# Three attention layers with feed-forward, linear and hyperbolic stages over 2048 tokens

A Trainium2 kernel in raw Bass, and a series of changes to it. Each change is traced through the code, then its result is given.

The kernel runs a fixed `PROGRAM` of token stages and three attention layers over 2048 tokens, with a separate instruction stream for each engine and semaphores between them. Attention treats the 16 heads in four groups of four, and `plan` lays out one step list per pass that merges the row-maximum work (`max`, `neg`, `mtr`) with scores, value products (`pv`), saves and output transposes (`otr`). The tensor and vector engines both walk that list, counting slots with `ring`. In PSUM, banks 0 to 3 form two slots of two banks, banks 4 to 6 are a ring of scores and bank 7 collects the output. The rotary layer adds a second score term, which the tensor engine accumulates for most units and the vector engine adds from `ARK` for the units in `L.added`.

## The inputs

The reference program's inputs, by name, type and shape:

~~~text
L0_attn_a_x: float32 [1, 2048, 256]
L0_attn_a_Wq: float32 [256, 256]
L0_attn_a_Wk: float32 [256, 256]
L0_attn_a_Wv: float32 [256, 256]
L0_attn_a_Wo: float32 [256, 256]
L0_attn_b_Wq: float32 [256, 256]
L0_attn_b_Wk: float32 [256, 256]
L0_attn_b_Wv: float32 [256, 256]
L0_attn_b_Wo: float32 [256, 256]
L0_ffn_w_gate: float32 [1024, 256]
L0_ffn_w_up: float32 [1024, 256]
L0_ffn_w_down: float32 [256, 1024]
L1_attn_a_W_attn: float32 [256, 768]
L1_attn_a_W_proj: float32 [256, 256]
L1_attn_a_lambda_q1: float32 [256]
L1_attn_a_lambda_k1: float32 [256]
L1_attn_a_lambda_q2: float32 [256]
L1_attn_a_lambda_k2: float32 [256]
L1_attn_b_Wkv: float32 [256, 64]
L1_attn_b_Wkup: float32 [64, 256]
L1_attn_b_Wvup: float32 [64, 256]
L1_attn_b_Wq: float32 [256, 256]
L1_attn_b_Wqr: float32 [256, 64]
L1_attn_b_Wkr: float32 [64, 64]
L1_attn_b_Wo: float32 [256, 256]
L1_ffn_weight: float32 [256, 256]
L1_ffn_scale: float32 [256]
~~~

## The kernel

This version passes the check below. Parts that the changes do not touch are left out, as marked.

~~~python
from contextlib import ExitStack
import numpy as np
import concourse.bass as bass
from concourse import mybir
F32 = mybir.dt.float32
BF16 = mybir.dt.bfloat16
I32 = mybir.dt.int32
ALU = mybir.AluOpType
ACT = mybir.ActivationFunctionType
AX = mybir.AxisListType
P = 128
T, D, HID = 2048, 256, 1024
H, DH = 16, 16
NB = T // P
CH = 512
NC = T // CH
BPC = CH // P
KD = D // P
HG = 4
NG = H // HG
W1 = 1024
PARTS = 3
SROWS = 6 * DH
MROW = SROWS
KROWS = SROWS + PARTS
ROPE = 64
LATENT = 64
LN_EPS = 1e-5
EPS = 1e-7
LOWEST = -3.0e38
LAMBDA_INIT = 0.2
DIFF_SCALE = (D // H // 2) ** -0.5
MAX_NORM = 0.99
LAG = 2
SETS = 3
RING2 = 3
class Count:
    def __init__(self, base=0):
        self.base, self.k = base, 0
    def next(self):
        self.k += 1
        return self.base + self.k
class Layer:
    def __init__(self, name, causal, zeros, rope, sem):
        self.name, self.causal, self.zeros, self.rope = name, causal, zeros, rope
        self.units = []
# ... lines 47 to 92 left out
        self.chain = s("chain")
    def diagonal(self, u):
        kind, c, sb, off = self.units[u]
        return self.causal and kind == "s" and sb >= BPC * c
    def plan(self):
        width = lambda u: (CH - self.units[u][3]) / CH
        ones, chunk_end = [], {}
        for n, (j, tb, i, s0, w, diag) in enumerate(self.jobs):
            for x in range(0, w, CH):
                ones.append((min(CH, w - x) / CH, ("max", n, x // CH)))
            if n + 1 == len(self.jobs) or self.jobs[n + 1][1] // BPC > tb // BPC:
                c = tb // BPC
                ones += [(0.5, ("neg", c)), (4.0, ("mtr", c))]
                chunk_end[c] = sum(x[0] for x in ones)
        total = sum(x[0] for x in ones)
        twos = []
        for u in range(self.n_unit + LAG):
            if u < self.n_unit and self.units[u][0] != "m":
                r = 4 if self.rope and u not in self.added else 1
                twos += [(r * width(u), ("score", u, j)) for j in range(HG)]
            if u >= LAG:
                k = u - LAG
                twos.append((4.3 * width(k) if self.units[k][0] == "s" else 6.0, ("pv", k)))
        whole = sum(x[0] for x in twos)
        start, run = {}, 0.0
        for cost, step in twos:
            if step[0] == "score" and step[1] in self.chunk_first and step[2] == 0:
                start[self.chunk_first.index(step[1])] = run / whole
            run += cost
        lead = max(chunk_end[c] - start[c] * total for c in range(NC)) + MARGIN * total
        n_lead, run = 0, 0.0
        while run < lead:
            run += ones[n_lead][0]
            n_lead += 1
        slots = lambda k: sum(s[0] == "mtr" or (s[0] == "max" and s[2] == 0) for _, s in ones[:k])
        while slots(n_lead) % 2 or (ones[n_lead][1][0] == "max" and ones[n_lead][1][2] > 0) or ones[n_lead][1][0] == "mtr":
            n_lead += 1
        self.first = [s + (0,) for _, s in ones[:n_lead]]
        def merge(ahead):
            steps, late, run, given, at = [], [], 0.0, 0.0, 0
            for cost, step in twos:
                while at < len(ahead) and (given < run / whole * total or late):
                    if late and not (ahead[at][1][0] == "max" and ahead[at][1][2] > 0):
                        break
                    given += ahead[at][0]
                    steps.append(ahead[at][1])
                    at += 1
                if late and late[0][0] <= run:
                    steps.append(late.pop(0)[1])
                steps.append(step)
                run += cost
                if step[0] == "pv" and step[1] in self.chunk_last:
                    c = self.chunk_last.index(step[1])
                    steps.append(("save", c))
                    late.append((run + 6.0, ("otr", c)))
            steps += [s for _, s in ahead[at:]]
            return steps + [s for _, s in late]
        rest = [(x, s + (0,)) for x, s in ones[n_lead:]]
        self.stage = merge(rest + [(x, s + (1,)) for x, s in ones[:n_lead]])
        self.last = merge(rest)
KEPT = 8
AR_RING = 3
AR_OUT = 4
MARGIN = 0.04
CHAIN_NEG = 4
CHAIN_OUT = 1
def build(nc, a, out):
    nc.disable_value_cache = True
    ctx = ExitStack()
    with ctx:
        def sb(name, shape, dt=F32):
            return ctx.enter_context(nc.sbuf_tensor(name, shape, dt))
        def sem(name):
            return ctx.enter_context(nc.semaphore(name))
        X = sb("X", [P, NB, D])
        HT = sb("HT", [P, NC, KD, CH])
        ON = HT[:].rearrange("p c k t -> p (c k t)").rearrange("p (b d) -> p b d", d=D)
        VALL = sb("VALL", [P, NB, D])
        VG = sb("VG", [P, NB, HG, 2 * DH])
        QF = sb("QF", [P, 2 * HG * T // 2])
        KF = sb("KF", [P, 2 * HG * T // 2])
        QS = QF[:].bitcast(BF16)
        KS = KF[:].bitcast(BF16)
        PF = sb("PF", [P, SETS * HG * CH])
        PT = PF[:].rearrange("p (u j t) -> p u j t", u=SETS, j=HG)
        WA = sb("WA", [P, 6144])
        WB = sb("WB", [P, 4096])
        WC = sb("WC", [P, 3072])
        MASKS = sb("MASKS", [P, 2, W1], BF16)
        JUNK = sb("JUNK", [P, W1], BF16)
        OS = sb("OS", [P, CH])
        IDF = sb("IDF", [P, P])
        IDB = sb("IDB", [P, P], BF16)
        ONE = sb("ONE", [P, 1])
        ONESEL = sb("ONESEL", [P, P], BF16)
        MP = sb("MP", [P, 2, NC, HG, BPC])
        MX = sb("MX", [P, 2, HG, BPC])
        NM = sb("NM", [P, HG, PARTS, BPC], BF16)
        MR = sb("MR", [P, P], BF16)
        RZ = sb("RZ", [P, BPC, HG])
        ST = sb("ST", [P, BPC, 6])
        MV = sb("MV", [P, BPC, 2])
        NW = sb("NW", [P, 8, BPC])
        LAM = sb("LAM", [P, 8])
        QSC = sb("QSC", [P, 1])
        SEL = sb("SEL", [P, 2])
        PS = ctx.enter_context(nc.psum_tensor("PS", [P, 8 * CH], F32))
        bank = lambda b, n=CH, o=0: PS[:, b * CH + o:b * CH + o + n]
        GT = QF[:, 0:4096].rearrange("p (m t) -> p m t", t=CH)
        LNH = QF[:, 4096:6144].rearrange("p (x b d) -> p x b d", x=2, d=D)
        OT = QF[:, 6144:8192].rearrange("p (x k t) -> p x k t", x=2, k=KD)
        TH = PF[:, 0:1024].rearrange("p (x t) -> p x t", x=2)
        TA = PF[:, 1024:2048].rearrange("p (x t) -> p x t", x=2)
        Y2 = PF[:, 2048:3072].rearrange("p (b d) -> p b d", d=D)
        CUM = PF[:, 2048:4096].rearrange("p (x k t) -> p x k t", x=2, k=KD)
        CKV = PF[0:LATENT, 3072:4096].rearrange("p (x t) -> p x t", x=2)
        VH = PF[:, 4096:5120].rearrange("p (k t) -> p k t", k=KD)
        VS = PF[:, 5120:6144].rearrange("p (x t) -> p x t", x=2)
        STG = PF[:, 4096:5632].bitcast(BF16).rearrange("p (x i t) -> p x i t", x=2, i=PARTS)
        RA = QF[0:ROPE, 0:1024].rearrange("p (x t) -> p x t", x=2)
        COS = KF[0:ROPE, 0:T]
        SIN = KF[0:ROPE, T:2 * T]
        WGT = WA[:, 0:2048].rearrange("p (k m) -> p k m", k=KD)
        WUT = WA[:, 2048:4096].rearrange("p (k m) -> p k m", k=KD)
        WDT = WA[:, 4096:6144].rearrange("p (m d) -> p m d", d=D)
        sq = lambda w, o: w[:, o:o + KD * D].rearrange("p (k n) -> p k n", k=KD)
        W0 = {x: sq(WB, 512 * i) for i, x in enumerate(("q", "k", "v", "o"))}
        WL = {x: sq(WB, 2048 + 512 * i) for i, x in enumerate(("q", "k", "v", "o"))}
        WAT = WB[:, 0:1536].rearrange("p (k n) -> p k n", k=KD)
        W1A = {"q": sq(WB, 1536), "k": sq(WB, 2048), "v": WAT[:, :, 2 * D:3 * D], "o": sq(WB, 2560)}
        FG = WC[:, 0:2048].rearrange("p (b j d) -> p b j d", b=NB, j=HG)
        W2 = {"q": sq(WC, 0), "o": sq(WC, 512)}
        WN = sq(WC, 1024)
        SCALE = WC[:, 1536:1792]
        WKV = WC[:, 1792:1920].rearrange("p (k n) -> p k n", k=KD)
        WQR = [WC[:, 1920 + 128 * i:2048 + 128 * i].rearrange("p (k n) -> p k n", k=KD) for i in range(2)]
        WKR = [WC[0:LATENT, 2176 + 64 * i:2240 + 64 * i] for i in range(2)]
        WKUP = WC[0:LATENT, 2304:2560]
        WVUP = WC[0:LATENT, 2560:2816]
        RS = WA[:, 0:5120].bitcast(BF16).rearrange("p (i t) -> p i t", t=T)
        AR = [WA[:, 5120:6144], WC[:, 1792:2816], MASKS[:].rearrange("p i s -> p (i s)").bitcast(F32)]
        ARK = WB[:, 0:KEPT * CH].rearrange("p (n t) -> p n t", n=KEPT)
        ARS = PF[:, 0:AR_OUT * W1].rearrange("p (n s) -> p n s", n=AR_OUT)
        ROPE_Q, ROPE_K = (0, 1, 2), (3, 3, 4)
        NAT = {"gate": QF[:, 0:2048].rearrange("p (m d) -> p m d", d=D),
               "up": QF[:, 2048:4096].rearrange("p (m d) -> p m d", d=D),
               "down": QF[:, 6144:8192].rearrange("p (r m) -> p r m", r=KD)}
        NATL = {x: PF[:, 512 * i:512 * (i + 1)].rearrange("p (e d) -> p e d", e=KD) for i, x in enumerate(("q", "k", "v", "o"))}
        LV = PF[:, 3072:4096].rearrange("p (i d) -> p i d", d=D)
        L0 = Layer("a", True, True, False, sem)
        L1 = Layer("b", False, False, False, sem)
        L2 = Layer("c", True, False, True, sem)
        scr = {(L.name, w): nc.dram_tensor(f"parts_{L.name}_{w}", (PARTS, D, T), BF16, kind="Internal").ap()
               for L in (L0, L1, L2) for w in "qk"}
        scr_ar = nc.dram_tensor("rope_scores", (NB, P, T), F32, kind="Internal").ap()
        scr_r = {w: nc.dram_tensor(f"rope_parts_{w}", (PARTS, ROPE, T), BF16, kind="Internal").ap() for w in "qk"}
        x_in = sem("x_in")
        x_ins = [x_in] + [sem(f"x_in{c}") for c in range(1, NC)]
# ... lines 251 to 255 left out
        rope_tab_in = sem("rope_tab_in")
        const_ready = sem("const_ready")
        gp = sem("gp")
        d_ready, d_free = sem("d_ready"), sem("d_free")
        a_ready, a_free = sem("a_ready"), sem("a_free")
        tanh_ready = sem("tanh_ready")
        v_used = sem("v_used")
        norm_ready = sem("norm_ready")
        split_ready = sem("split_ready")
        parts_ready = sem("parts_ready")
        parts_out = [sem("parts_out0"), sem("parts_out1")]
        n2_ready, n2_tanh = sem("n2_ready"), sem("n2_tanh")
        lam_dots, lam_exp, lam_done = sem("lam_dots"), sem("lam_exp"), sem("lam_done")
        perm_done = sem("perm_done")
        l1w_free = sem("l1w_free")
        out_dma = sem("out_dma")
        vc = sem("vc")
        x_done = sem("x_done")
        ar_out = [sem(f"ar_out{i}") for i in range(AR_OUT)]
        ar_in = [sem(f"ar_in{i}") for i in range(AR_RING)]
        att = {"A": L0, "B": L1, "C": L2}
        def each(*kinds):
            return [(k, c) for k in kinds for c in range(NC)]
        PROGRAM = [("in", each("in", "p0")), ("A", None), ("", each("o0", "ffn", "lin", "ffn", "p1")), ("B", None),
                   ("", each("o1", "hyp", "p2", "ar")), ("C", None), ("", each("o2", "hypout"))]
        HAS_NORM = {"in", "o0", "ffn", "lin", "o1", "hyp", "o2"}
        OUTW = {"o0": W0["o"], "o1": W1A["o"], "o2": W2["o"], "lin": WL["o"]}
        PROJ = {"p0": (L0, W0, T ** -0.5), "p1": (L1, W1A, None), "p2": (L2, W2, (DH + ROPE) ** -0.5)}
        N_TRANSPOSED = 16
        BANKS = {"in": (0, 0), "p0": (4, 2), "p1": (4, 2), "p2": (8, 3), "o0": (2, 2), "o1": (2, 2), "o2": (2, 2),
                 "ffn": (18, 0), "lin": (6, 2), "hyp": (2, 0), "hypout": (2, 0)}
        ar_banks = lambda c: (BPC * (c + 1), sum(L2.units[u][1] == c for u in L2.added))
        D_COUNT, A_COUNT, HT_AT = {}, {}, []
# ... lines 289 to 303 left out
        L_KEY = {"a": "A", "b": "B", "c": "C"}
        block = ctx.enter_context(nc.Block())
        STACK_DMAS = 16 * 12
        ROW_DMAS = 16 * HG
        PARTS_ORDER = [("q", 0), ("q", 1), ("k", 0), ("k", 1)]
        N_CONST = 8
        passed = {n: sem(f"passed_{n}") for n in ("sp", "pool", "dve")}
        def settled(name, engine):
            engine.sem_inc(passed[name], 1)
        @block.sync
        def _(sp):
# ... lines 315 to 323 left out
            for x in ("q", "k", "v", "o"):
                sp.dma_start(NATL[x], km(a["L0b_" + x])).then_inc(w_nat_in, 16)
            for i, x in enumerate(("lq1", "lk1", "lq2", "lk2")):
                sp.dma_start(LV[:, i, :], a[x].partition_broadcast(P)).then_inc(lam_in, 16)
            sp.dma_start(SEL[:], a["rows"]).then_inc(lam_in, 16)
            parts = Count()
            def parts_to_dram(dst, rows):
                n = parts.next() - 1
                sp.wait_ge(parts_ready, n + 1)
                sp.dma_start(dst, STG[0:rows, n % 2, :, :]).then_inc(parts_out[n % 2], 16)
            def project(kind, c):
                L = PROJ[kind][0]
                t = slice(c * CH, (c + 1) * CH)
                for w, e in PARTS_ORDER:
                    parts_to_dram(scr[L.name, w][:, e * P:(e + 1) * P, t].rearrange("i f t -> f i t"), P)
                if L.rope:
                    for w in "qk":
                        parts_to_dram(scr_r[w][:, :, t].rearrange("i f t -> f i t"), ROPE)
            def load_stacks(L, group, parity):
                def rows(w, i):
                    x = scr[L.name, w][i, bass.ds(group * (HG * DH), HG * DH), :]
                    return x.rearrange("(j d) t -> d j t", d=DH)
                for dst, w, order in ((QS, "q", (0, 0, 0, 1, 1, 2)), (KS, "k", (0, 1, 2, 0, 1, 0))):
                    for n, i in enumerate(order):
                        x = dst[n * DH:(n + 1) * DH, bass.ds(parity * (HG * T), HG * T)]
                        sp.dma_start(x.rearrange("d (j t) -> d j t", j=HG), rows(w, i)).then_inc(L.stack_in, 16)
            def max_rows(L, parity, c, ring):
                sp.wait_ge(L.slot_free, ring)
                settled("sp", sp)
                n = PARTS * BPC
                for j in range(HG):
                    dst = QS[MROW:KROWS, bass.ds(parity * (HG * T) + (j * T + c * CH), CH)]
                    sp.dma_start(dst.rearrange("i (n t) -> i n t", t=P), MR[j * n:(j + 1) * n, :]).then_inc(L.max_rows_in, 16)
            def ar_load(L, n):
                tb, i, s0, w = L.tiles[n]
                sp.dma_start(AR[n % AR_RING][:, 0:w], scr_ar[tb, :, s0:s0 + w]).then_inc(ar_in[n % AR_RING], 16)
            def rows_of(L, steps, group, base, more=True):
                ring = 0
                for step in steps:
# ... lines 363 to 372 left out
            def parts_in_dram():
                for i in range(2):
                    sp.wait_ge(parts_out[i], 16 * ((parts.k + 1 - i) // 2))
            def rope_tiles(L, c, d0):
                if c == 0:
                    parts_in_dram()
                    rq, rk = scr_r["q"], scr_r["k"]
                    for i, (top, bottom) in enumerate(((rq[0], rq[0]), (rq[1], rq[1]), (rq[0], rq[2]), (rk[0], rk[1]), (rk[2], rk[0]))):
                        sp.dma_start(RS[0:ROPE, i, :], top).then_inc(L.rope_in, 16)
                        sp.dma_start(RS[ROPE:P, i, :], bottom).then_inc(L.rope_in, 16)
                    load_stacks(L, 0, 0)
                for n, (tb, i, s0, w) in enumerate(L.tiles):
                    if tb // BPC == c:
                        d0 += (w + CH - 1) // CH
                        sp.wait_ge(d_free, d0)
                        sp.dma_start(scr_ar[tb, :, s0:s0 + w], ARS[:, n % AR_OUT, 0:w]).then_inc(ar_out[n % AR_OUT], 16)
            def attention(L):
                if not L.rope:
# ... lines 391 to 394 left out
                if L.rope:
                    for i in range(AR_OUT):
                        sp.wait_ge(ar_out[i], 16 * len(L.tiles[i::AR_OUT]))
                    for n in range(AR_RING):
                        ar_load(L, n)
# ... lines 400 to 409 left out
            for kind, steps in PROGRAM:
# ... lines 411 to 427 left out
                for k, c, d0, a0 in steps:
# ... lines 429 to 432 left out
                    if (k, c) == ("p2", 0):
                        sp.wait_ge(L1.pv_done, NG * L1.n_unit)
                        sp.dma_start(COS, a["cos"]).then_inc(rope_tab_in, 16)
                        sp.dma_start(SIN, a["sin"]).then_inc(rope_tab_in, 16)
                    if k in PROJ:
                        project(k, c)
# ... lines 439 to 446 left out
        def _(pool):
            g_ = nc.gpsimd
            order = Count()
            def link(ins):
                ins.then_inc(gp, 1)
                pool.wait_ge(gp, order.next())
            consts = Count()
            def constant(ins):
                ins.then_inc(const_ready, 1)
                pool.wait_ge(const_ready, consts.next())
# ... lines 457 to 471 left out
            def split(rows):
                n = parts.next() - 1
                pool.wait_ge(split_ready, n + 1)
                link(g_.tensor_copy(STG[0:rows, n % 2, 1, :], TA[0:rows, n % 2, :]))
                g_.tensor_tensor(STG[0:rows, n % 2, 2, :], TA[0:rows, n % 2, :], STG[0:rows, n % 2, 1, :], ALU.subtract)\
                    .then_inc(parts_ready, 1)
            def stage(L, g):
# ... lines 479 to 484 left out
                for step in L.stage:
# ... lines 486 to 489 left out
                    if L.diagonal(u):
                        tile = PT[:, u % SETS, j, off:off + P]
                        pool.wait_ge(L.exp_done, g * L.n_exp + (L.exp_no[u] + j + 1))
                        settled("pool", pool)
                        g_.affine_select(out=tile, in_=tile, compare_op=ALU.is_ge, fill=0.0, base=0,
                                         pattern=[[1, P]], channel_multiplier=-1).then_inc(L.mask_done, 1)
                    if kind == "e":
# ... lines 497 to 502 left out
                        if m >= SETS and j == 0:
                            pool.wait_ge(L.pv_done, g * L.n_unit + (m - SETS + 1))
                        pool.wait_ge(L.exp_done, g * L.n_exp + (L.exp_no[u] + j + 1))
                        settled("pool", pool)
                        v = lambda s: PT[:, s, j, :].rearrange("p (b t) -> p b t", t=P)
# ... lines 508 to 510 left out
            for kind, steps in PROGRAM:
                if steps is None:
                    L = att[kind]
# ... lines 514 to 535 left out
        def _(pe):
            mm = nc.tensor.matmul
            nd, na = Count(), Count()
            def d_bank():
                n = nd.next() - 1
                if n >= 4:
                    pe.wait_ge(d_free, n - 3)
                return n % 4
            def a_bank():
                n = na.next() - 1
                if n >= 4:
                    pe.wait_ge(a_free, n - 3)
                return 4 + n % 4
            def over_k(dst, left, right, n=KD):
                for k in range(n):
                    ins = mm(dst, left(k), right(k), start=k == 0, stop=k == n - 1)
                return ins
            def rope_product(dst, left, l0, m, right, r0, n, start=True):
                for r in range(3):
                    ins = mm(dst, RS[:, left[r], l0:l0 + m], RS[:, right[r], r0:r0 + n], start=start and r == 0, stop=r == 2)
                return ins
# ... lines 557 to 575 left out
            def norm_transposes(n):
                pe.wait_ge(norm_ready, n + 1)
                for k in range(KD):
                    b = a_bank()
                    for i in range(BPC):
                        ins = nc.tensor.transpose(bank(b, P, i * P), LNH[:, n % 2, i, k * P:(k + 1) * P], IDF[:])
                    ins.then_inc(a_ready, 1)
            def token_major(left, right, n_k, ring, ready, wide=2):
                for h in range(BPC // 2):
                    b = ring()
                    for i in range(2):
                        ins = over_k(bank(b, D, i * D), lambda k: left(k, 2 * h + i), right, n_k)
                    ins.then_inc(ready, 1)
            def main(k, c, d0, a0):
# ... lines 590 to 593 left out
                if k in ("p0", "p1"):
                    L, W, _ = PROJ[k]
# ... lines 596 to 603 left out
                if k == "p2":
                    L, W, _ = PROJ[k]
# ... lines 606 to 612 left out
                    for e in range(KD):
                        b = d_bank()
                        mm(bank(b), WKUP[:, e * P:(e + 1) * P], CKV[:, c % 2, :], start=True, stop=True).then_inc(d_ready, 1)
                    for i in range(2):
                        b = d_bank()
                        over_k(bank(b)[0:ROPE], lambda kk: WQR[i][:, kk, :], ht).then_inc(d_ready, 1)
                    for i in range(2):
                        b = d_bank()
                        mm(bank(b)[0:ROPE], WKR[i], CKV[:, c % 2, :], start=True, stop=True).then_inc(d_ready, 1)
                    token_major(lambda kk, i: CKV[:, c % 2, blk(i)], lambda kk: WVUP, 1, a_bank, a_ready)
                if k in ("o0", "o1", "o2"):
# ... lines 624 to 650 left out
                if k == "ar":
                    if c == 0:
                        pe.wait_ge(L2.rope_in, 16 * 10)
                    for tb, i, s0, w in L2.tiles:
                        if tb // BPC != c:
                            continue
                        for x in range(s0, s0 + w, CH):
                            b, width = d_bank(), min(CH, s0 + w - x)
                            rope_product(bank(b, width), ROPE_Q, tb * P, P, ROPE_K, x, width).then_inc(d_ready, 1)
                    for u in L2.added:
                        if L2.units[u][1] == c:
                            rope_product(bank(a_bank()), ROPE_K, L2.units[u][2] * P, P, ROPE_Q, c * CH, CH).then_inc(a_ready, 1)
                if k in ("hyp", "hypout"):
                    token_major(lambda kk, i: HT[:, c, kk, blk(i)], lambda kk: WN[:, kk, :], KD, d_bank, d_ready)
            def max_piece(L, n, x, slot, off):
                j, tb, i, s0, w, diag = L.jobs[n]
                s0, width = s0 + x * CH, min(CH, w - x * CH)
                ins = mm(bank(slot + x, width), QS[0:SROWS, off + j * T + tb * P:off + j * T + (tb + 1) * P],
                         KS[0:SROWS, off + j * T + s0:off + j * T + s0 + width], start=True, stop=True)
                if (x + 1) * CH >= w:
                    ins.then_inc(L.slot_ready, 1)
            def attention_steps(L, steps, group, base):
                ring = Count(base)
                for step in steps:
                    if step[0] in ("mtr", "otr") or (step[0] == "max" and step[2] == 0):
                        n = ring.next()
                        if n > 2:
                            pe.wait_ge(L.slot_free, n - 2)
                        slot = (n - 1) % 2 * 2
                    if step[0] == "max":
                        _, job, x, nxt = step
                        if job == 0 and x == 0:
                            pe.wait_ge(L.stack_in, (group + nxt + 1) * STACK_DMAS)
                        max_piece(L, job, x, slot, (group + nxt) % 2 * HG * T)
                    if step[0] == "mtr":
                        pe.wait_ge(L.neg_ready, (group + step[2]) * NC + step[1] + 1)
                        dst = bank(slot).bitcast(BF16)[0:PARTS * HG * BPC, 0:P]
                        nc.tensor.transpose(dst, NM[:].rearrange("p j i n -> p (j i n)"), IDB[:]).then_inc(L.slot_ready, 1)
                    if step[0] == "otr":
                        pe.wait_ge(L.out_saved, group * NC + (step[1] + 1))
                        for i in range(BPC):
                            ins = nc.tensor.transpose(bank(slot, P, i * P), OS[:, i * P:(i + 1) * P], IDF[:])
                        ins.then_inc(L.slot_ready, 1)
                    if step[0] == "score":
                        _, u, j = step
                        kind, c, sb_, off = L.units[u]
                        off2 = group % 2 * HG * T + j * T
                        if u in L.chunk_first and j == 0:
                            pe.wait_ge(L.max_rows_in, (group * NC + c + 1) * ROW_DMAS)
                        n = L.exp_no[u] + j
                        if n >= RING2:
                            pe.wait_ge(L.exp_done, group * L.n_exp + (n - RING2 + 1))
                        q = QS[0:KROWS, off2 + c * CH + off:off2 + (c + 1) * CH]
                        dst = bank(4 + n % RING2, CH - off)
                        if kind == "e":
                            ins = mm(dst, ONESEL[0:KROWS, :], q, start=True, stop=True)
                        else:
                            k = KS[0:KROWS, off2 + sb_ * P:off2 + (sb_ + 1) * P]
                            rope = L.rope and u not in L.added
                            ins = mm(dst, k, q, start=True, stop=not rope)
                            if rope:
                                ins = rope_product(dst, ROPE_K, sb_ * P, P, ROPE_Q, c * CH + off, CH - off, start=False)
                        ins.then_inc(L.score_ready, 1)
                    if step[0] == "pv":
                        u = step[1]
                        kind, c, sb_, off = L.units[u]
                        first, last = u == 0 or u - 1 in L.chunk_last, u in L.chunk_last
                        if first and c == 0:
                            pe.wait_ge(L.v_ready, group * 4 + 1)
                        if kind == "s" and sb_ % 4 == 0 and c == (sb_ // 4 if L.causal else 0):
                            pe.wait_ge(L.v_ready, group * 4 + (sb_ // 4 + 1))
                        if kind == "e" and c == 0:
                            pe.wait_ge(L.suffix_ready, (group + 1) * (NB - 1))
                        if first and c > 0:
                            pe.wait_ge(L.out_saved, group * NC + c)
                        if kind == "m" or L.diagonal(u):
                            pe.wait_ge(L.mask_done, group * L.n_mask + (L.mask_no[u] + HG))
                        else:
                            pe.wait_ge(L.exp_done, group * L.n_exp + (L.exp_no[u] + HG))
                        pieces = [(off, CH)] if kind == "s" else [(i * P, (i + 1) * P) for i in range(BPC)]
                        for i, (t0, t1) in enumerate(pieces):
                            for j in range(HG):
                                V = VG[:, sb_, j, :] if kind == "s" else (FG if kind == "e" else VG)[:, BPC * c + i, j, :]
                                ins = mm(PS[32 * j:32 * j + 2 * DH, 7 * CH + t0:7 * CH + t1], V, PT[:, u % SETS, j, t0:t1],
                                         start=first, stop=last, tile_position=(0, 32 * j), skip_group_check=True)
                        ins.then_inc(L.pv_done, 1)
            def attention(L):
                pe.wait_ge(d_free, D_COUNT[L_KEY[L.name]])
                pe.wait_ge(a_free, A_COUNT[L_KEY[L.name]])
                pe.wait_ge(const_ready, N_CONST)
                attention_steps(L, L.first, 0, 0)
                for g in range(NG - 1):
                    attention_steps(L, L.stage, g, g * L.r_stage + L.r_first)
                g = NG - 1
                attention_steps(L, L.last, g, g * L.r_stage + L.r_first)
                pe.wait_ge(L.slot_free, NG * L.r_stage)
                pe.wait_ge(L.out_saved, NG * NC)
            pe.wait_ge(const_ready, 1)
            weight_transposes()
            norms = Count()
# ... lines 751 to 766 left out
        def _(act):
# ... lines 768 to 770 left out
            def take(dst, src_of, scale=1.0, rows=P):
                n = na.next() - 1
                act.wait_ge(a_ready, n + 1)
                src = src_of(4 + n % 4)
                if scale == 1.0:
                    return sc.copy(dst, src)
                return sc.mul(dst, src, scale)
            def weight_copies():
                for w in (WGT, WUT):
                    for k in range(KD):
                        for m in range(2):
                            take(w[:, k, m * CH:(m + 1) * CH], bank).then_inc(a_free, 1)
                for m in range(4):
                    take(WDT[:, 2 * m:2 * m + 2, :], lambda b: bank(b).rearrange("p (m d) -> p m d", d=D)).then_inc(a_free, 1)
                for w in ("q", "k", "v", "o"):
                    take(WL[w], lambda b: bank(b).rearrange("p (k e) -> p k e", k=KD)).then_inc(a_free, 1)
            def main(k, c, d0, a0):
# ... lines 788 to 793 left out
                if k in ("o0", "o1", "o2"):
                    for kk in range(KD):
                        take(OT[:, c % 2, kk, :], bank, 1.0 - LAMBDA_INIT if k == "o1" else 1.0).then_inc(a_free, 1)
                if k == "p2":
                    take(CKV[:, c % 2, :], lambda b: bank(b)[0:LATENT]).then_inc(a_free, 1)
# ... lines 799 to 817 left out
            def norm_copies(c):
                for k in range(KD):
                    take(HT[:, c, k, :], bank).then_inc(a_free, 1)
# ... lines 821 to 824 left out
            for kind, steps in PROGRAM:
                if steps is None:
                    L = att[kind]
                    if L.rope:
                        for i in range(AR_OUT):
                            act.wait_ge(ar_out[i], 16 * len(L.tiles[i::AR_OUT]))
                    with act.Fori(0, NG) as g:
                        for u in L.exps:
                            for j in range(HG):
                                n = L.exp_no[u] + j
                                off = L.units[u][3]
                                if u in L.added:
                                    act.wait_ge(L.rope_added, g * (HG * len(L.added)) + (HG * L.added[u] + j + 1))
                                else:
                                    act.wait_ge(L.score_ready, g * L.n_exp + (n + 1))
                                if j == 0 and u >= SETS:
                                    act.wait_ge(L.pv_done, g * L.n_unit + (u - SETS + 1))
                                if j == 0 and u >= SETS and L.units[u - SETS][0] == "e":
                                    act.wait_ge(L.mask_done, g * L.n_mask + (L.mask_no[u - SETS + 1] + HG))
                                sc.activation(PT[:, u % SETS, j, off:CH], bank(4 + n % RING2, CH - off), ACT.Exp).then_inc(L.exp_done, 1)
                    continue
                pending = None
# ... lines 847 to 852 left out
        def _(dve):
# ... lines 854 to 857 left out
            def link(*ins):
                for i in ins:
                    i.then_inc(vc, 1)
                    order.k += 1
                dve.wait_ge(vc, order.k)
            def bank_in():
                n = nd.next() - 1
                dve.wait_ge(d_ready, n + 1)
                return n % 4
            def rsqrt(dst, src, tmp):
                link(v.tensor_scalar(dst.bitcast(I32), src.bitcast(I32), 1, None, ALU.logical_shift_right))
                link(v.tensor_scalar(dst.bitcast(I32), dst.bitcast(I32), -1.0, float(0x5F3759DF), ALU.mult, ALU.add))
                for _ in range(4):
                    link(v.scalar_tensor_tensor(out=tmp, in0=dst, scalar=-0.5, in1=src, op0=ALU.mult, op1=ALU.mult))
                    link(v.tensor_tensor(tmp, tmp, dst, ALU.mult))
                    link(v.scalar_tensor_tensor(out=dst, in0=tmp, scalar=1.5, in1=dst, op0=ALU.add, op1=ALU.mult))
# ... lines 874 to 886 left out
            def residual(c):
                for h in range(2):
                    b = bank_in()
                    x = X[:, BPC * c + 2 * h:BPC * c + 2 * h + 2, :]
                    ins = v.tensor_tensor(x, bank(b).rearrange("p (b d) -> p b d", d=D), x, ALU.add)
                    ins.then_inc(d_free, 1)
                    order_x(ins)
            def order_x(ins):
                dve.wait_ge(d_free, nd.k)
            def parts(rows, n):
                if n >= 2:
                    dve.wait_ge(parts_out[n % 2], 16 * (n // 2))
                link(v.tensor_copy(STG[0:rows, n % 2, 0, :], TH[0:rows, n % 2, :]))
                v.tensor_tensor(TA[0:rows, n % 2, :], TH[0:rows, n % 2, :], STG[0:rows, n % 2, 0, :], ALU.subtract)\
                    .then_inc(split_ready, 1)
            def main(k, c, d0, a0):
# ... lines 903 to 979 left out
                if k in ("hyp", "hypout"):
# ... lines 981 to 990 left out
                    link(v.tensor_tensor(NW[:, 3, :], NW[:, 0, :], NW[:, 1, :], ALU.mult))
                    v.tensor_scalar(NW[:, 4, :], NW[:, 3, :], EPS, None, ALU.max).then_inc(n2_ready, 1)
                    dve.wait_ge(n2_ready, c_n2.next())
                    link(v.tensor_scalar(NW[:, 6, :], NW[:, 4, :], EPS, None, ALU.add))
# ... lines 995 to 1012 left out
            def attention_steps(L, steps, group, base, chain_base):
                ring, chain = Count(base), Count(chain_base)
                def clink(ins):
                    ins.then_inc(L.chain, 1)
                    dve.wait_ge(L.chain, chain.next())
                for step in steps:
# ... lines 1019 to 1023 left out
                    if step[0] == "max" and (step[2] + 1) * CH >= L.jobs[step[1]][4]:
# ... lines 1025 to 1028 left out
                        if L.rope:
# ... lines 1030 to 1032 left out
                            if j == 0:
                                dve.wait_ge(ar_in[a % AR_RING], 16 * ((group + step[3]) * (len(L.tiles) // AR_RING) + a // AR_RING + 1))
                            ins = v.tensor_tensor_reduce(out=JUNK[:, 0:w], in0=src, in1=AR[a % AR_RING][:, 0:w], scale=1.0,
                                                         scalar=LOWEST, op0=ALU.add, op1=ALU.max, accum_out=dst)
                        elif diag:
                            if n > 1:
                                dve.wait_ge(L.slot_free, n - 1)
                            low = 0.0 if L.zeros and tb < NB - 1 else LOWEST
                            ins = v.tensor_tensor_reduce(out=JUNK[:, 0:w], in0=src, in1=MASKS[:, 0 if L.zeros else 1, W1 - w:W1],
                                                         scale=1.0, scalar=low, op0=ALU.mult if L.zeros else ALU.add, op1=ALU.max,
                                                         accum_out=dst)
                        else:
                            ins = v.reduce_max(dst, src, AX.X)
                        ins.then_inc(L.slot_free, 1)
                    if step[0] == "score" and step[1] in L.added:
                        _, u, j = step
                        e = L.exp_no[u] + j
                        dve.wait_ge(L.score_ready, group * L.n_exp + e + 1)
                        b = bank(4 + e % RING2)
                        v.tensor_tensor(b, b, ARK[:, L.added[u], :], ALU.add).then_inc(L.rope_added, 1)
                    if step[0] == "neg":
                        c = step[1]
                        dve.wait_ge(L.slot_free, base + ring.k)
                        clink(v.tensor_tensor(MX[:, 0], MP[:, 0, c], MP[:, 1, c], ALU.max))
                        clink(v.tensor_scalar(NM[:, :, 0], MX[:, 0], -1.0, None, ALU.mult))
                        clink(v.scalar_tensor_tensor(out=MX[:, 1], in0=MX[:, 0], scalar=-1.0, in1=NM[:, :, 0],
                                                     op0=ALU.mult, op1=ALU.subtract))
                        clink(v.tensor_copy(NM[:, :, 1], MX[:, 1]))
                        v.tensor_tensor(NM[:, :, 2], MX[:, 1], NM[:, :, 1], ALU.subtract).then_inc(L.neg_ready, 1)
                    if step[0] == "mtr":
                        count = (group + step[2]) * NC + step[1]
                        if count > 0:
                            dve.wait_ge(L.max_rows_in, count * ROW_DMAS)
                        rows = PARTS * HG * BPC
                        v.tensor_copy(MR[0:rows, :], bank(slot).bitcast(BF16)[0:rows, 0:P]).then_inc(L.slot_free, 1)
                    if step[0] == "save":
                        dve.wait_ge(L.pv_done, group * L.n_unit + (L.chunk_last[step[1]] + 1))
                        v.tensor_copy(OS[:], bank(7)).then_inc(L.out_saved, 1)
                    if step[0] == "otr":
# ... lines 1072 to 1078 left out
            def lambdas():
                dve.wait_ge(lam_in, 16 * 5)
                link(*[v.tensor_tensor_reduce(out=JUNK[:, i * D:(i + 1) * D], in0=LV[:, 2 * i, :], in1=LV[:, 2 * i + 1, :], scale=1.0, scalar=0.0,
                                              op0=ALU.mult, op1=ALU.add, accum_out=LAM[:, i:i + 1]) for i in range(2)])
                v.tensor_copy(LAM[:, 4:6], LAM[:, 0:2]).then_inc(lam_dots, 1)
                dve.wait_ge(lam_exp, 1)
                link(v.tensor_tensor(LAM[:, 6:7], LAM[:, 2:3], LAM[:, 3:4], ALU.subtract))
                link(v.tensor_scalar(LAM[:, 6:7], LAM[:, 6:7], LAMBDA_INIT, -DIFF_SCALE, ALU.add, ALU.mult))
                link(v.tensor_scalar(LAM[:, 7:8], SEL[:, 0:1], DIFF_SCALE, None, ALU.mult))
                v.scalar_tensor_tensor(out=QSC[:], in0=SEL[:, 1:2], scalar=LAM[:, 6:7], in1=LAM[:, 7:8], op0=ALU.mult,
                                       op1=ALU.add).then_inc(lam_done, 1)
            def attention(L):
                link(v.memset(MP[:], LOWEST))
                if L.rope:
                    dve.wait_ge(a_free, A_COUNT[L_KEY[L.name]])
                attention_steps(L, L.first, 0, 0, 0)
                for g in range(NG - 1):
                    attention_steps(L, L.stage, g, g * L.r_stage + L.r_first, g * L.chain_stage + L.chain_first)
                g = NG - 1
                attention_steps(L, L.last, g, g * L.r_stage + L.r_first, g * L.chain_stage + L.chain_first)
# ... lines 1099 to 1112 left out
_NAMES = {"x": "L0_attn_a_x", "L0a_q": "L0_attn_a_Wq", "L0a_k": "L0_attn_a_Wk", "L0a_v": "L0_attn_a_Wv", "L0a_o": "L0_attn_a_Wo",
# ... lines 1114 to 1119 left out
def _shape_constants():
    inv = (1.0 / np.power(np.float32(10000.0), np.arange(0, ROPE, 2, dtype=np.float32) / np.float32(ROPE))).astype(np.float32)
    angle = np.outer(inv, np.arange(T, dtype=np.float32)).astype(np.float32)
    cos, sin = np.cos(angle).astype(np.float32), np.sin(angle).astype(np.float32)
    first = (np.arange(P) % DH < DH // 2).astype(np.float32)
    return {"cos": np.concatenate([cos, cos]), "sin": np.concatenate([-sin, sin]), "rows": np.stack([first, 1 - first], 1)}
def kernel(**inputs):
    import concourse.bacc as bacc
    from concourse.bass_utils import run_bass_kernel_spmd
    nc = bacc.Bacc("TRN2", target_bir_lowering=False, num_devices=1)
    given = {k: np.ascontiguousarray(inputs[n]) for k, n in _NAMES.items()}
    given.update(_shape_constants())
    arrays = {f"in_{k}": np.ascontiguousarray(x) for k, x in given.items()}
    aps = {k: nc.dram_tensor(f"in_{k}", x.shape, mybir.dt.from_np(x.dtype), kind="ExternalInput").ap() for k, x in given.items()}
    out = nc.dram_tensor("out_0", (1, T, D), F32, kind="ExternalOutput").ap()
    build(nc, aps, out)
    return run_bass_kernel_spmd(nc, [arrays], core_ids=[0]).results[0]["out_0"]
~~~

## The check

Each version is built for the chip and then run in the instruction-level simulator with its race detector on. The run must end, and the outputs must be finite and agree with the reference within bounds. A version can fail by a data race (a PSUM bank conflict among them), a semaphore race, a deadlock, NaN or inf, wrong values, a read of memory that it has not written, or a refusal by the build. The simulator fills memory that was never written with NaN and refuses most reads of bytes that still belong to an earlier tile.

## Change 1, to the kernel above

~~~diff
--- before.py
+++ after.py
@@ -108,7 +108,9 @@
         twos = []
         for u in range(self.n_unit + LAG):
             if u < self.n_unit and self.units[u][0] != "m":
-                r = 4 if self.rope and u not in self.added else 1
+                r = 4 if self.rope else 1
+                if u in self.added:
+                    r = 0.2
                 twos += [(r * width(u), ("score", u, j)) for j in range(HG)]
             if u >= LAG:
                 k = u - LAG
@@ -131,7 +133,7 @@
         def merge(ahead):
             steps, late, run, given, at = [], [], 0.0, 0.0, 0
             for cost, step in twos:
-                while at < len(ahead) and (given < run / whole * total or late):
+                while at < len(ahead) and (given < (run + cost / 2) / whole * total or late):
                     if late and not (ahead[at][1][0] == "max" and ahead[at][1][2] > 0):
                         break
                     given += ahead[at][0]
~~~

The change makes the planning cost of a score on a unit in `L.added` 0.2 and has `merge` pace the `ahead` steps by the middle of each score or pv step. Two things are to be checked: whether every `("mtr", c)` still precedes the first score of chunk c that waits on `max_rows_in`, and whether the new order leaves no circular wait among `slot_free`, `rope_added` and `exp_done`.

`start[c]` is `run / whole` at chunk c's first score, and `merge` walks the same `twos`, so both see the 0.2. `L.first` carries at least `chunk_end[c] - start[c] * total + MARGIN * total`. At that score the pacing loop has given at least `start[c] * total`, and `cost / 2` only raises this. Together they pass `chunk_end[c]`, so `("mtr", c)` is listed. `late` does not block it: with `LAG = 2`, the pv closing chunk c - 1 follows chunk c's first score, and two full-width pv steps at 4.3 use up the hold of 6.0 before chunk c + 1.

The tensor and vector engines walk one list. Slot n waits for `slot_free` at n - 2, freed at an earlier entry. Score n waits for exponentials through n - 3. An added score's exponential waits for `rope_added`, given at that score's own entry after `score_ready`, and unit u's exponential waits for the pv of u - 3, listed before u's scores. Each of these waits points to an earlier entry or, for `rope_added`, to the score's own entry, so no circle closes among them. On the vector engine an added score between two pieces sets `e` and leaves `n` alone; on the tensor engine a score does set `n`, but `slot` was fixed at piece 0.

Verdict: it passes the check.

Result: the version passed the check.

## Change 2, on top of change 1

~~~diff
--- before.py
+++ after.py
@@ -133,7 +133,7 @@
         def merge(ahead):
             steps, late, run, given, at = [], [], 0.0, 0.0, 0
             for cost, step in twos:
-                while at < len(ahead) and (given < (run + cost / 2) / whole * total or late):
+                while at < len(ahead) and (given < run / whole * total or late):
                     if late and not (ahead[at][1][0] == "max" and ahead[at][1][2] > 0):
                         break
                     given += ahead[at][0]
~~~

The change returns the pacing test in `merge` to `run` instead of `run + cost / 2`, keeping the 0.2 cost for units in `L.added`. Two things are to be checked: whether `lead` with `MARGIN` still puts every `("mtr", c)` ahead of chunk c's first score, including while `late` holds `ahead` back, and whether no `("otr", c)` takes a slot between two pieces of one `max` job.

With `late` empty, the pacing loop ends only when `given` has reached `run / whole * total` or `ahead` is used up. At chunk c's first score `run / whole` equals `start[c]`, since both loops add the same costs, 0.2 included. Adding the `lead` already in `L.first` gives at least `chunk_end[c]` plus 0.04 of `total`, so `("mtr", c)` stands earlier. The hold opens after the pv that closes chunk c - 1, which `LAG = 2` puts behind the scores of chunk c's second unit. It lasts 6.0, and two full-width pv steps make 8.6, so the loop has caught up before chunk c + 1 starts.

An `otr` is appended by `late.pop(0)`, which stands after the pacing loop in each pass. While `late` is filled, the `or late` term keeps that loop going regardless of pace, and it breaks only where the next entry is not a `max` piece with index above 0. An open job is therefore finished first and none is begun until the pop. At the tail, `ahead[at:]` precedes what remains of `late`. The tensor engine's `slot` stays the job's own.

Verdict: it passes the check.

Result: the version passed the check.

## Change 3, to the kernel above

~~~diff
--- before.py
+++ after.py
@@ -666,7 +666,11 @@
                 j, tb, i, s0, w, diag = L.jobs[n]
                 s0, width = s0 + x * CH, min(CH, w - x * CH)
                 ins = mm(bank(slot + x, width), QS[0:SROWS, off + j * T + tb * P:off + j * T + (tb + 1) * P],
-                         KS[0:SROWS, off + j * T + s0:off + j * T + s0 + width], start=True, stop=True)
+                         KS[0:SROWS, off + j * T + s0:off + j * T + s0 + width], start=True, stop=not L.rope)
+                if L.rope:
+                    for r in range(3):
+                        ins = mm(bank(slot + x, width), RS[:, ROPE_Q[r], tb * P:(tb + 1) * P],
+                                 RS[:, ROPE_K[r], s0:s0 + width], start=False, stop=r == 2)
                 if (x + 1) * CH >= w:
                     ins.then_inc(L.slot_ready, 1)
             def attention_steps(L, steps, group, base):
@@ -706,10 +710,11 @@
                             ins = mm(dst, ONESEL[0:KROWS, :], q, start=True, stop=True)
                         else:
                             k = KS[0:KROWS, off2 + sb_ * P:off2 + (sb_ + 1) * P]
-                            rope = L.rope and u not in L.added
-                            ins = mm(dst, k, q, start=True, stop=not rope)
-                            if rope:
-                                ins = rope_product(dst, ROPE_K, sb_ * P, P, ROPE_Q, c * CH + off, CH - off, start=False)
+                            ins = mm(dst, k, q, start=True, stop=not L.rope)
+                            if L.rope:
+                                for r in range(3):
+                                    ins = mm(dst, RS[:, ROPE_K[r], sb_ * P:(sb_ + 1) * P],
+                                             RS[:, ROPE_Q[r], c * CH + off:(c + 1) * CH], start=False, stop=r == 2)
                         ins.then_inc(L.score_ready, 1)
                     if step[0] == "pv":
                         u = step[1]
@@ -738,6 +743,8 @@
                 pe.wait_ge(d_free, D_COUNT[L_KEY[L.name]])
                 pe.wait_ge(a_free, A_COUNT[L_KEY[L.name]])
                 pe.wait_ge(const_ready, N_CONST)
+                if L.rope:
+                    pe.wait_ge(L.rope_in, 16 * 10)
                 attention_steps(L, L.first, 0, 0)
                 for g in range(NG - 1):
                     attention_steps(L, L.stage, g, g * L.r_stage + L.r_first)
~~~

The change has the tensor engine accumulate the three `RS` products into every rope-layer `max_piece` and every rope-layer key score, after a wait on `rope_in`. Two things are to be checked: whether each score of a unit in `L.added` receives the rope term exactly once, counting the vector add of `ARK`, and whether each maximum in `MP` does so, counting the `AR` operand.

In the "ar" stage the tensor engine forms, for each u in `L2.added`, `rope_product` of `ROPE_K` at the key block and `ROPE_Q` at `c * CH`; `ARK` keeps these. The vector engine still runs `v.tensor_tensor(b, b, ARK[:, L.added[u], :], ALU.add)` on such a score, and the exponential waits for its `rope_added`. The new loop accumulates the same three products into the same bank for every key unit, added ones included. An added score is therefore q·k plus twice the rope term, while the other units hold it once.

For the maxima, `max_piece` now leaves q·k plus rope in the slot, and `tensor_tensor_reduce` with `op0=ALU.add` adds the `AR` tile, the same term from `scr_ar`, again. `MP` so takes a maximum with the term doubled. This second fault shifts all keys of a query alike, which a softmax cancels.

The first fault does not cancel. Keys in added units gain a factor of exp(rope) against the query's other keys. The wait for `16 * 10` matches the ten `rope_in` transfers, so nothing stops the run, and the output values are wrong.

Verdict: it gives wrong values.

Result: the version gave wrong values.

~~~text
output 0 (1, 2048, 256): relative error 1.618e-01 (under 2e-2 is asked for); farthest at (0, 715, 159): 7.707823753356934 for 2.346095323562622
~~~

## Change 4, on top of change 1

~~~diff
--- before.py
+++ after.py
@@ -99,10 +99,10 @@
         ones, chunk_end = [], {}
         for n, (j, tb, i, s0, w, diag) in enumerate(self.jobs):
             for x in range(0, w, CH):
-                ones.append((min(CH, w - x) / CH, ("max", n, x // CH)))
+                ones.append((min(CH, w - x) / CH + (0.2 if x + CH >= w else 0), ("max", n, x // CH)))
             if n + 1 == len(self.jobs) or self.jobs[n + 1][1] // BPC > tb // BPC:
                 c = tb // BPC
-                ones += [(0.5, ("neg", c)), (4.0, ("mtr", c))]
+                ones += [(0.5, ("neg", c)), (2.0, ("mtr", c))]
                 chunk_end[c] = sum(x[0] for x in ones)
         total = sum(x[0] for x in ones)
         twos = []
~~~

The change adds 0.2 to the planned cost of each `max` job's last piece and lowers that of `mtr` from 4.0 to 2.0. Two things are to be checked: whether the recomputed `lead` still places every `("mtr", c)` before the score that waits on its `max_rows_in`, and whether the new `n_lead` leaves `L.first` with whole `max` jobs and an even slot count.

`chunk_end`, `total`, `lead` and the sum that advances `n_lead` all use the costs in `ones`, and `rest` hands those costs on to `given`. A chunk's `neg` and `mtr` now weigh 2.5, and each job 0.2 more, in every one of these sums. At chunk c's first score `given` has reached `start[c] * total`, so with `lead` the listed cost passes `chunk_end[c]`, which ends with `("mtr", c)`. The hold by `late` opens behind chunk c's first score because of `LAG = 2`, and its 6.0 is counted in `twos`, whose costs are unchanged; two full-width pv steps at 4.3 exceed it before chunk c + 1.

After `run` reaches `lead`, a second loop moves `n_lead` on while `slots(n_lead) % 2` is nonzero, or the next entry is a piece with index above 0, or an `mtr`. `slots` counts entries, not costs, so new weights cannot mislead it. `L.first` thus ends on a whole job or behind an `mtr`, with an even count. No later call of `attention_steps` opens on a piece whose `slot` was never set.

Verdict: it passes the check.

Result: the version passed the check.
